# A change to a kernel

A Trainium2 kernel in raw Bass. Each change is traced through the code before it is run; then its result is given, and at the end why.

## The inputs

From the reference program:

~~~python
kernel_name = 'mk_gps_d1_gnn_r8_83e2a5'
~~~

The reference program's inputs, by name, type and shape:

~~~text
x: float32 [12500, 256]
src: int32 [200000]
dst: int32 [200000]
edge_weight: float32 [200000]
L0_gnn_weight: float32 [256, 256]
L0_mix_Wq: float32 [256, 256]
L0_mix_bq: float32 [256]
L0_mix_Wk: float32 [256, 256]
L0_mix_bk: float32 [256]
L0_mix_Wv: float32 [256, 256]
L0_mix_bv: float32 [256]
L0_mix_Wo: float32 [256, 256]
L0_mix_bo: float32 [256]
L0_mix_W1: float32 [256, 1024]
L0_mix_b1: float32 [1024]
L0_mix_W2: float32 [1024, 256]
L0_mix_b2: float32 [256]
L0_mix_ln1_g: float32 [256]
L0_mix_ln1_b: float32 [256]
L0_mix_ln2_g: float32 [256]
L0_mix_ln2_b: float32 [256]
L0_ffn_sW1: float32 [256, 256]
L0_ffn_sb1: float32 [256]
L0_ffn_sW2: float32 [256, 128]
L0_ffn_sb2: float32 [128]
L0_ffn_sW3: float32 [128, 256]
L0_ffn_sb3: float32 [256]
L0_ffn_eW1: float32 [4, 256, 128]
L0_ffn_eb1: float32 [4, 128]
L0_ffn_eW2: float32 [4, 128, 64]
L0_ffn_eb2: float32 [4, 64]
L0_ffn_eW3: float32 [4, 64, 256]
L0_ffn_eb3: float32 [4, 256]
L0_ffn_gW: float32 [256, 4]
L0_ffn_gb: float32 [4]
~~~

## The kernel

This version passes the check below. Parts that the changes do not touch are left out, as marked.

~~~python
from contextlib import ExitStack
import concourse.bass as bass
from concourse import mybir
ALU = mybir.AluOpType
ACT = mybir.ActivationFunctionType
AX = mybir.AxisListType
F32, BF16, I32 = mybir.dt.float32, mybir.dt.bfloat16, mybir.dt.int32
N, D, E = 12500, 256, 200000
T = 125
NT = N // T
P = 128
H2 = D // P
HEADS, DH = 8, 32
HPH = P // DH
RW = 3
FF = 1024
FC = FF // P
NE, EH2 = 4, 64
COLS = E // T
STREAMS = 4
SC = COLS // STREAMS
BODY = 4
TURNS = NT // BODY
RANKS = SC // (2 * TURNS)
HALF = RANKS // 2
BATCH = HALF * STREAMS
CH = 16
GROUPS = -(-((E + NT * (P - 1)) // P) // (2 * CH)) * 2
CHUNKS = GROUPS * CH
CPP = 16
CPART = CHUNKS // CPP
GROUP = CH * P
SLOTS = (GROUPS + 2) * GROUP
assert RANKS * 2 * TURNS == SC and SC * STREAMS == COLS and COLS * T == E and CPP * CPART == CHUNKS and CPART <= T
ZEROS = GROUP * RW // 2
LN_EPS = 1e-5
A_STEPS, B_STEPS, B_FRONT, E_STEPS, E_FRONT = 68, 80, 10, 46, 20
KVW = P + HPH
class Steps:
    def __init__(self, engine, sem, base=0):
        self.engine, self.sem, self.base, self.n = engine, sem, base, 0
    def then(self, instruction):
        self.n += 1
        instruction.then_inc(self.sem, 1)
        self.engine.wait_ge(self.sem, self.base + self.n)
def build(nc, x, src, dst, edge_weight, Wg, Wq, bq, Wk, bk, Wv, bv, Wo, bo, W1, b1, W2, b2, g1, be1, g2, be2,
          sW1, sb1, sW2, sb2, sW3, sb3, eW1, eb1, eW2, eb2, eW3, eb3, gW, gb, out):
    ctx = ExitStack()
    with ctx:
        def sb(name, shape, dt=F32):
            return ctx.enter_context(nc.sbuf_tensor(name, shape, dt))
        def sem(name):
            return ctx.enter_context(nc.semaphore(name))
        def sems(name, n):
            return [sem(f"{name}{i}") for i in range(n)]
        banks = [ctx.enter_context(nc.psum_tensor(f"bank{i}", [P, 512], F32)) for i in range(8)]
        support_d = nc.dram_tensor("support_rows", [N, D], F32, kind="Internal").ap()
        xn_d = nc.dram_tensor("xn_rows", [N, D], F32, kind="Internal").ap()
        q_d = nc.dram_tensor("q_phi", [NT, P, H2 * T], F32, kind="Internal").ap()
        table_d = nc.dram_tensor("edge_table", [SLOTS, RW], F32, kind="Internal").ap()
        binof_d = nc.dram_tensor("chunk_offsets", [CHUNKS], I32, kind="Internal").ap()
        wg = sb("wg", [P, H2, D])
        wq, wk, wv, wo = (sb(n, [P, H2, D]) for n in ("wq", "wk", "wv", "wo"))
        w1 = sb("w1", [P, H2, FF])
        w2 = sb("w2", [P, FC, D])
        sw1 = sb("sw1", [P, H2, D])
        sw2 = sb("sw2", [P, H2, P])
# ... lines 68 to 75 left out
        rows = {n: sb(n, [T, D]) for n in ("bkr", "bvr", "bor", "g1r", "be1r", "b2r", "g2r", "be2r", "sb3r")}
# ... lines 77 to 80 left out
        before = sb("before", [T, T], BF16)
# ... lines 82 to 84 left out
        kvb = sb("kvb", [P, H2, KVW])
# ... lines 86 to 90 left out
        PAIRS = CH // 2
        AHEAD = 4
        WORK = 54 * 1024 // 4
        work = sb("work", [P, WORK])
        acc_flat = acc[:, :, :].rearrange("p a b -> p (a b)")
        top = [0]
        def carve(shape, dt=F32, memory=work):
            words = 1
            for s in shape[1:]:
                words *= s
            words = words if dt != BF16 else -(-words // 2)
            a = memory[0:shape[0], top[0]:top[0] + words]
            top[0] += words
            assert top[0] <= memory.shape[1], top[0]
            if dt != F32:
                a = a.bitcast(dt)
            if len(shape) > 2:
                names = "abcd"[:len(shape) - 1]
                a = a.rearrange(f"p ({' '.join(names)}) -> p {' '.join(names)}",
                                **{k: s for k, s in zip(names, shape[1:])})
            return a
        src_i, dst_i = (carve([T, COLS], I32, acc_flat) for _ in range(2))
        wgt, grp, srcf = (carve([T, COLS], F32, acc_flat) for _ in range(3))
        iota_i = carve([T, P], I32, acc_flat)
        zeros = carve([GROUPS + 2, ZEROS], F32, acc_flat)
        hist = carve([T, STREAMS, NT], F32, acc_flat)
        total, chunks_f, nothing, first, cum, ended = (carve([T, NT], F32, acc_flat) for _ in range(6))
        chunks_i = carve([T, NT], I32, acc_flat)
        chunk_i, bin_i = (carve([CPART, CPP], I32, acc_flat) for _ in range(2))
        chunk_f, bin_f = (carve([CPART, CPP], F32, acc_flat) for _ in range(2))
        top[0] = 0
        rec = carve([T, COLS, RW])
# ... lines 123 to 125 left out
        slot_f = carve([T, BATCH])
        slot_i, slot_t = carve([T, BATCH], I32), carve([T, BATCH], I32)
        addr = [carve([T, BATCH], I32) for _ in range(2)]
        ring = [carve([T, BATCH, RW]) for _ in range(2)]
        ln, ln2 = carve([T, 16]), carve([T, 16])
        spread_top = top[0]
        qT = [carve([P, H2 * T]) for _ in range(2)]
        xr = [carve([T, D]) for _ in range(2)]
        xo = [carve([T, D]) for _ in range(2)]
        zr = carve([T, H2, HPH])
        at = carve([T, D])
        atT, x1T = carve([P, H2 * T]), carve([P, H2 * T])
        r1 = carve([T, D])
        x1 = [carve([T, D]) for _ in range(2)]
        r2 = carve([T, D])
        hT = carve([P, FC, T])
        top[0] = spread_top
        xnT, qb, qe = (carve([P, H2 * T]) for _ in range(3))
        qphi = [carve([P, H2 * T]) for _ in range(2)]
        top[0] = 0
        xt, xn, sup = ([carve([T, D], F32, acc_flat) for _ in range(2)] for _ in range(3))
        kb, ke, kphi = (carve([T, D], F32, acc_flat) for _ in range(3))
        vt = carve([T, H2, P + 1], F32, acc_flat)
        top[0] = 0
        rowbuf = [[carve([P, D]) for _ in range(CH)] for _ in range(2)]
# ... lines 151 to 177 left out
        stored = sems("stored", BODY)
        mix_in = sems("mix_in", BODY)
        sums_open, kvb_made, mix_used, b_step = sem("sums_open"), sem("kvb_made"), sem("mix_used"), sem("b_step")
        at_ps, at_made, atT_ps, atT_made, wo_ps, r1_made, x1_made, x1T_ps, x1T_made, h_ps, h_made, ff_ps, ff_read = (
            sem(n) for n in ("at_ps", "at_made", "atT_ps", "atT_made", "wo_ps", "r1_made", "x1_made", "x1T_ps",
                             "x1T_made", "h_ps", "h_made", "ff_ps", "ff_read"))
        var1_made, std1_made, var2_made, std2_made = (sem(n) for n in ("var1_made", "std1_made", "var2_made", "std2_made"))
# ... lines 185 to 193 left out
        def moments(steps, dve, source, stats):
            steps.then(dve.bn_stats(stats[:, 0:6], source))
            dve.sem_inc(gate, 1)
            steps.then(dve.bn_aggr(stats[:, 6:8], stats[:, 0:6]))
# ... lines 198 to 214 left out
        blocks += [(ew1[:, :, e, :], eW1[e].rearrange("(h p) n -> p h n", p=P)) for e in range(NE)]
        broadcasts = [(rows[n][:, :], d.partition_broadcast(T)) for n, d in
                      (("bkr", bk), ("bvr", bv), ("bor", bo), ("g1r", g1), ("be1r", be1), ("b2r", b2), ("g2r", g2),
                       ("be2r", be2), ("sb3r", sb3))] + [(gbr[:, :], gb.partition_broadcast(T))]
        n_loads = len(columns) + len(blocks) + len(broadcasts)
        with nc.Block() as block:
            @block.sync
            def _(sp):
                for a, d in ((src_i, src), (dst_i, dst), (wgt, edge_weight)):
                    sp.dma_start(a, d.rearrange("(p c) -> p c", p=T)).then_inc(edges_in, 16)
                for a, d in blocks + broadcasts:
                    sp.dma_start(a, d).then_inc(loads, 16)
                with nc.allow_non_contiguous_dma(reason="bias columns, once"):
                    for a, d in columns:
                        sp.dma_start(a, d).then_inc(loads, 16)
                for s, n in ((rank_next, 2), (x_used, 2), (sup_read, 1), (kv_read, 1), (kv_added, 1),
                             (stored[2], 48), (stored[3], 48), (mix_used, 2), (ff_read, 1),
                             (pair_ps, 2 * PAIRS), (acc_step, 2 * AHEAD), (l3_read, 1), (gate_read, 1),
                             (out_stored[0], 16), (out_stored[1], 16)):
                    sp.sem_inc(s, n)
                sp.wait_ge(loads, 16 * n_loads)
                sp.wait_ge(base_made, 1)
                sp.dma_start(binof_d.rearrange("(p c) -> p c", p=CPART), bin_i).then_inc(bins_out, 16)
                sp.wait_ge(bins_out, 16)
            @block.gpsimd
            def _(pool):
                pool.iota(iota_i, pattern=[[1, P]], base=0, channel_multiplier=0).then_inc(made, 1)
                pool.iota(chunk_i, pattern=[[1, CPP]], base=0, channel_multiplier=CPP).then_inc(made, 1)
                pool.iota(iota_n[:, :], pattern=[[1, T]], base=0, channel_multiplier=0,
                          allow_small_or_imprecise_dtypes=True).then_inc(pool_step, 1)
                pool.memset(zeros, 0.0).then_inc(made, 1)
                pool.memset(kvb[:, :, :], 0.0).then_inc(made, 1)
                pool.memset(ident[:, :], 0.0).then_inc(pool_step, 1)
                pool.memset(ones_b[:, :], 1.0).then_inc(pool_step, 1)
                pool.memset(ones_f[:, :], 1.0).then_inc(pool_step, 1)
                pool.memset(zero_b[:, :], 0.0).then_inc(pool_step, 1)
                pool.memset(tiebreak[:, :, :], 1.0).then_inc(pool_step, 1)
                pool.memset(eps[:, 0:1], LN_EPS).then_inc(pool_step, 1)
                pool.memset(eps[:, 1:2], -0.5).then_inc(pool_step, 1)
                pool.wait_ge(pool_step, 8)
                pool.affine_select(out=ident[:, :], in_=ident[:, :], compare_op=ALU.not_equal, fill=1.0, base=0,
                                   pattern=[[-1, P]], channel_multiplier=1).then_inc(pool_step, 1)
                pool.affine_select(out=before[:, :], in_=ones_b[:, 0:T], compare_op=ALU.is_gt, fill=0.0, base=0,
                                   pattern=[[1, T]], channel_multiplier=-1).then_inc(pool_step, 1)
                pool.affine_select(out=upto[:, :], in_=ones_b[:, 0:T], compare_op=ALU.is_ge, fill=0.0, base=0,
                                   pattern=[[-1, T]], channel_multiplier=1).then_inc(pool_step, 1)
                pool.affine_select(out=tiebreak[:, :, :], in_=tiebreak[:, :, :], compare_op=ALU.is_gt, fill=0.0,
                                   base=0, pattern=[[1, NE], [-1, NE]], channel_multiplier=0).then_inc(pool_step, 1)
                pool.wait_ge(made, 4)
                table_rows = table_d.rearrange("(p c) w -> p (c w)", p=GROUPS + 2)
                for k in range(2):
                    pool.dma_start(table_rows[:, k * ZEROS:(k + 1) * ZEROS], zeros).then_inc(scattered[k], 16)
                pool.wait_ge(pool_step, 12)
                for k in range(2):
                    pool.wait_ge(scattered[k], 16)
            MAGIC = 12582912.0
# ... lines 271 to 312 left out
            def _(pe):
                counts = banks[7][:, 0:STREAMS * NT]
                pe.sem_inc(hist_mm, 2)
                pe.wait_ge(pool_step, 12)
                pe.wait_ge(hist_hot, 1)
                pe.matmul(counts, zero_b[:, :], hot[0].rearrange("p k b -> p (k b)"), start=True, stop=False,
                          skip_group_check=True)
                with pe.Fori(0, SC // 2) as i:
                    for h in range(2):
                        pe.wait_ge(hist_hot, 2 * i + h + 1)
                        pe.matmul(counts, ones_b[:, :], hot[h].rearrange("p k b -> p (k b)"), start=False, stop=False,
                                  skip_group_check=True).then_inc(hist_mm, 1)
        ranks = banks[0][0:T, 0:STREAMS * NT]
        groups = grp_b.rearrange("p (k r) -> p k r", k=STREAMS)
        records = rec.rearrange("p (k r) w -> p k r w", k=STREAMS)
        def rank_hot(dve, r, h):
            dve.wait_ge(rank_next, r + 1)
            dve.tensor_tensor(hot[h], groups[:, :, bass.ds(r, 1)].to_broadcast([T, STREAMS, NT]),
                              iota_b[:, :].unsqueeze(1).to_broadcast([T, STREAMS, NT]), ALU.is_equal).then_inc(hot_made, 1)
        def rank_sum(dve, r, u):
            dve.wait_ge(rank_ps, r + 1)
            dve.tensor_tensor(prod, ranks.rearrange("p (k b) -> p k b", k=STREAMS), hot[u % 2],
                              ALU.mult).then_inc(rank_read, 1)
            dve.wait_ge(rank_read, r + 1)
            dve.tensor_reduce(slot_f[:, u * STREAMS:(u + 1) * STREAMS], prod, AX.X, ALU.add).then_inc(rank_step, 1)
        def rank_before(pe, r, h):
            pe.wait_ge(hot_made, r + 1)
            pe.matmul(ranks, before[:, :], hot[h].rearrange("p k b -> p (k b)"), start=False, stop=False,
                      skip_group_check=True).then_inc(rank_ps, 1)
        def rank_advance(pe, r, h):
            pe.wait_ge(rank_read, r + 1)
            pe.matmul(ranks, upto[:, :], hot[h].rearrange("p k b -> p (k b)"), start=False, stop=False,
                      skip_group_check=True).then_inc(rank_next, 1)
        def addresses(dve, turn, b, s):
            dve.wait_ge(rank_step, RANKS * turn + HALF * (b + 1))
            s.then(dve.tensor_copy(slot_i, slot_f))
            s.then(dve.tensor_scalar(slot_t, slot_i, P - 1, 4, ALU.bitwise_and, ALU.logical_shift_left))
            s.then(dve.scalar_tensor_tensor(slot_t, slot_i, -GROUP, slot_t, ALU.bitwise_and, ALU.bitwise_or))
            s.then(dve.tensor_scalar(slot_i, slot_i, 7, CH - 1, ALU.logical_shift_right, ALU.bitwise_and))
            dve.wait_ge(scattered[b], 16 * BATCH * turn + 16)
            dve.tensor_tensor(addr[b], slot_i, slot_t, ALU.bitwise_or).then_inc(addr_made, 1)
        def ring_records(act, turn, b):
            act.wait_ge(scattered[b], 16 * BATCH * turn + 16)
            act.sem_inc(gate, 1)
            act.copy(ring[b].rearrange("p (u k) w -> p k u w", u=HALF),
                     records[:, :, bass.ds(RANKS * turn + HALF * b, HALF), :]).then_inc(ring_made, 1)
        def scatter(pool, turn, b):
            pool.wait_ge(addr_made, 2 * turn + b + 1)
            pool.wait_ge(ring_made, 2 * turn + b + 1)
            pool.sem_inc(pool_go, 1)
            for c in range(BATCH):
                pool.indirect_dma_start(table_d, bass.IndirectOffsetOnAxis(addr[b][:, c:c + 1], 0), ring[b][:, c, :],
                                        None).then_inc(scattered[b], 16)
        kv_sum = [banks[1][:, 0:P + 1], banks[2][:, 0:P + 1]]
        with nc.Block() as block:
            @block.sync
            def _(sp):
                with sp.Fori(0, TURNS) as i:
                    for j in range(BODY):
                        sp.wait_ge(x_used, BODY * i + j + 1)
                        sp.dma_start(xt[j % 2], x[bass.ds((BODY * i + j) * T, T), :]).then_inc(x_in[j], 16)
            @block.gpsimd
            def _(pool):
                with pool.Fori(0, TURNS) as i:
                    for b in range(2):
                        scatter(pool, i, b)
# ... lines 379 to 421 left out
            def _(act):
                with act.Fori(0, TURNS) as i:
                    for j in range(BODY):
                        t = BODY * i + j
                        if j % 2 == 0:
                            ring_records(act, i, j // 2)
                        act.wait_ge(xT_ps, t + 1)
                        act.copy(xnT, banks[3][:, 0:H2 * T]).then_inc(xnT_made, 1)
                        act.wait_ge(km_made, t + 1)
                        act.activation(ke, ke, ACT.Exp).then_inc(ke_made, 1)
                        act.wait_ge(q_ps, t + 1)
                        for m in range(H2):
                            mm = act.activation(qb[:, m * T:(m + 1) * T], banks[6][:, m * T:(m + 1) * T], ACT.Identity,
                                                bias=bqc[:, m:m + 1])
                        mm.then_inc(qb_made, 1)
                        act.wait_ge(stored[(j + 2) % BODY], 48 * i + 48)
                        act.wait_ge(sup_ps, t + 1)
                        act.copy(sup[j % 2], banks[4][0:T, 0:D]).then_inc(sup_read, 1)
                        act.wait_ge(qm_made, t + 1)
                        act.activation(qe, qe, ACT.Exp).then_inc(qe_made, 1)
                        act.wait_ge(sup_read, t + 2)
                        act.dma_start(support_d[bass.ds(t * T, T), :], sup[j % 2]).then_inc(stored[j], 16)
                        act.dma_start(xn_d[bass.ds(t * T, T), :], xn[j % 2]).then_inc(stored[j], 16)
                        act.wait_ge(qphi_made, t + 1)
                        act.dma_start(q_d[bass.ds(t, 1)].rearrange("t p c -> (t p) c"), qphi[j % 2]).then_inc(stored[j], 16)
                for j in range(BODY):
                    act.wait_ge(stored[j], 48 * (TURNS + (j >= 2)))
            @block.vector
            def _(dve):
                dve.memset(vt[:, :, P:P + 1], 1.0)
                dve.wait_ge(sums_open, 1)
                with dve.Fori(0, TURNS) as i:
                    a = Steps(dve, a_step, A_STEPS * i)
                    for j in range(BODY):
                        t, r = BODY * i + j, RANKS * i + 2 * j
# ... lines 457 to 459 left out
                        rsqrt_newton(a, dve, ln)
                        dve.wait_ge(stored[(j + 2) % BODY], 48 * i + 48)
                        dve.tensor_scalar(xn[j % 2], xt[j % 2], ln[:, 6:7], ln[:, 8:9], ALU.subtract,
                                          ALU.mult).then_inc(xn_made, 1)
                        dve.wait_ge(xn_made, t + 1)
                        dve.sem_inc(x_used, 1)
                        rank_sum(dve, r, 2 * j % HALF)
                        rank_hot(dve, r + 1, 1)
                        dve.wait_ge(kv_ps, t + 1)
                        dve.wait_ge(kv_added, t + 1)
                        a.then(dve.tensor_tensor(kb, banks[5][0:T, 0:D], rows["bkr"][:, :], ALU.add))
                        dve.tensor_scalar(ke, kb, 0.0, None, ALU.min).then_inc(km_made, 1)
                        dve.tensor_tensor(vt[:, :, 0:P], banks[5][0:T, D:2 * D].rearrange("p (f c) -> p f c", f=H2),
                                          rows["bvr"][:, :].rearrange("p (f c) -> p f c", f=H2), ALU.add).then_inc(kv_read, 1)
                        dve.wait_ge(ke_made, t + 1)
                        dve.wait_ge(kv_read, t + 2)
                        dve.scalar_tensor_tensor(kphi, kb, 0.0, ke, ALU.max, ALU.add).then_inc(kphi_made, 1)
                        dve.wait_ge(qb_made, t + 1)
                        dve.tensor_scalar(qe, qb, 0.0, None, ALU.min).then_inc(qm_made, 1)
                        rank_sum(dve, r + 1, 2 * j % HALF + 1)
                        dve.wait_ge(qe_made, t + 1)
                        dve.scalar_tensor_tensor(qphi[j % 2], qb, 0.0, qe, ALU.max, ALU.add).then_inc(qphi_made, 1)
                        if j % 2:
                            addresses(dve, i, j // 2, a)
                    assert a.n == A_STEPS, a.n
                dve.wait_ge(kv_added, NT + 1)
                for f in range(H2):
                    for h in range(HPH):
                        q = slice(h * DH, (h + 1) * DH)
                        dve.tensor_copy(kvb[q, f, q], kv_sum[f][q, q]).then_inc(kvb_made, 1)
                        dve.tensor_copy(kvb[q, f, P + h:P + h + 1], kv_sum[f][q, P:P + 1]).then_inc(kvb_made, 1)
        with nc.Block() as block:
            @block.sync
            def _(sp):
                def load(i, j):
                    t = BODY * i + j
                    sp.wait_ge(mix_used, t + 1)
                    sp.dma_start(qT[j % 2], q_d[bass.ds(t, 1)].rearrange("t p c -> (t p) c")).then_inc(mix_in[j], 16)
                    sp.dma_start(xr[j % 2], xn_d[bass.ds(t * T, T), :]).then_inc(mix_in[j], 16)
                    sp.dma_start(xo[j % 2], x[bass.ds(t * T, T), :]).then_inc(mix_in[j], 16)
                with sp.Fori(0, TURNS) as i:
                    for j in range(BODY):
                        load(i, j)
            @block.gpsimd
            def _(pool):
                with pool.Fori(TURNS, 2 * TURNS) as i:
                    for b in range(2):
                        scatter(pool, i, b)
                for b in range(2):
                    pool.wait_ge(scattered[b], 16 * BATCH * 2 * TURNS + 16)
            attn = banks[1][0:T, 0:H2 * KVW]
            @block.tensor
            def _(pe):
                def attend(i, j):
                    pe.wait_ge(mix_in[j], 48 * i + 48)
                    for f in range(H2):
                        mm = pe.matmul(attn[:, f * KVW:(f + 1) * KVW], qT[j % 2][:, f * T:(f + 1) * T], kvb[:, f, :],
                                       start=True, stop=True)
                    mm.then_inc(at_ps, 1)
                def turn_attention(t):
                    pe.wait_ge(at_made, t + 1)
                    for f in range(H2):
                        mm = pe.transpose(banks[2][:, f * T:(f + 1) * T], at[:, f * P:(f + 1) * P], ident[0:T, 0:T])
                    mm.then_inc(atT_ps, 1)
                def project(t):
                    pe.wait_ge(atT_made, t + 1)
                    for f in range(H2):
                        mm = pe.matmul(banks[3][0:T, 0:D], atT[:, f * T:(f + 1) * T], wo[:, f, :], start=f == 0,
                                       stop=f == H2 - 1)
                    mm.then_inc(wo_ps, 1)
                def turn_x1(t, j):
                    pe.wait_ge(x1_made, t + 1)
                    for f in range(H2):
                        mm = pe.transpose(banks[4][:, f * T:(f + 1) * T], x1[j % 2][:, f * P:(f + 1) * P],
                                          ident[0:T, 0:T])
                    mm.then_inc(x1T_ps, 1)
                def widen(t, c):
                    if c == 0:
                        pe.wait_ge(x1T_made, t + 1)
                        pe.wait_ge(ff_read, t + 1)
                    for m in range(c * FC // 2, (c + 1) * FC // 2):
                        for f in range(H2):
                            mm = pe.matmul(banks[5 + c][:, m % 4 * T:(m % 4 + 1) * T], w1[:, f, m * P:(m + 1) * P],
                                           x1T[:, f * T:(f + 1) * T], start=f == 0, stop=f == H2 - 1)
                    mm.then_inc(h_ps, 1)
                def narrow(t):
                    pe.wait_ge(h_made, t + 1)
                    for m in range(FC):
                        mm = pe.matmul(banks[7][0:T, 0:D], hT[:, m, :], w2[:, m, :], start=m == 0, stop=m == FC - 1)
                    mm.then_inc(ff_ps, 1)
                def turn(i, last=False):
                    for j in range(BODY):
                        t, r = BODY * i + j, RANKS * (i + TURNS) + 2 * j
                        front = not (last and j == BODY - 1)
                        n = (i, j + 1) if j < BODY - 1 else (i + 1, 0)
                        rank_before(pe, r, 0)
                        if front:
                            attend(*n)
                        widen(t, 0)
                        rank_advance(pe, r, 0)
                        if front:
                            turn_attention(t + 1)
                        widen(t, 1)
                        rank_before(pe, r + 1, 1)
                        if front:
                            project(t + 1)
                        narrow(t)
                        rank_advance(pe, r + 1, 1)
                        if front:
                            turn_x1(t + 1, j + 1)
                pe.wait_ge(kvb_made, 4 * HPH)
                attend(0, 0)
                turn_attention(0)
                project(0)
                turn_x1(0, 0)
                with pe.Fori(0, TURNS - 1) as i:
                    turn(i)
                turn(TURNS - 1, last=True)
            @block.scalar
            def _(act):
                def copies(t):
                    act.wait_ge(atT_ps, t + 1)
                    act.copy(atT, banks[2][:, 0:H2 * T]).then_inc(atT_made, 1)
                def hidden(t, c):
                    act.wait_ge(h_ps, 2 * t + c + 1)
                    for m in range(c * FC // 2, (c + 1) * FC // 2):
                        mm = act.activation(hT[:, m, :], banks[5 + c][:, m % 4 * T:(m % 4 + 1) * T], ACT.Relu,
                                            bias=b1c[:, m:m + 1])
                    if c:
                        mm.then_inc(h_made, 1)
                def x1_copy(t):
                    act.wait_ge(x1T_ps, t + 1)
                    act.copy(x1T, banks[4][:, 0:H2 * T]).then_inc(x1T_made, 1)
                def turn(i, last=False):
                    for j in range(BODY):
                        t = BODY * i + j
                        front = not (last and j == BODY - 1)
                        if j % 2 == 0:
                            ring_records(act, i + TURNS, j // 2)
                        hidden(t, 0)
                        if front:
                            copies(t + 1)
                        hidden(t, 1)
                        if front:
                            deviation(t + 1, var1_made, std1_made, ln)
                            x1_copy(t + 1)
                        deviation(t, var2_made, std2_made, ln2)
                def deviation(t, variance, made, stats):
                    act.wait_ge(variance, t + 1)
                    act.activation(stats[:, 9:10], stats[:, 7:8], ACT.Sqrt, bias=eps[:, 0:1]).then_inc(made, 1)
                copies(0)
                deviation(0, var1_made, std1_made, ln)
                x1_copy(0)
                with act.Fori(0, TURNS - 1) as i:
                    turn(i)
                turn(TURNS - 1, last=True)
            @block.vector
            def _(dve):
                def normalise(b, i, j):
                    t = BODY * i + j
                    dve.wait_ge(at_ps, t + 1)
                    halves = attn.rearrange("p (f c) -> p f c", f=H2)
                    b.then(dve.tensor_scalar(zr, halves[:, :, P:KVW], 1e-6, None, ALU.add))
                    b.then(dve.reciprocal(zr, zr))
                    for f in range(H2):
                        mm = dve.tensor_tensor(at[:, f * P:(f + 1) * P].rearrange("p (h e) -> p h e", h=HPH),
                                               halves[:, f, 0:P].rearrange("p (h e) -> p h e", h=HPH),
                                               zr[:, f, :].unsqueeze(2).to_broadcast([T, HPH, DH]), ALU.mult)
                    mm.then_inc(at_made, 1)
                def first_norm(b, i, j):
                    t = BODY * i + j
                    b.then(dve.tensor_tensor(xr[j % 2], xr[j % 2], rows["bor"][:, :], ALU.add))
                    dve.wait_ge(wo_ps, t + 1)
                    b.then(dve.tensor_tensor(r1, banks[3][0:T, 0:D], xr[j % 2], ALU.add))
                    moments(b, dve, r1, ln)
                    dve.sem_inc(var1_made, 1)
                    dve.wait_ge(std1_made, t + 1)
                    b.then(dve.reciprocal(ln[:, 8:9], ln[:, 9:10]))
                    b.then(dve.tensor_scalar(r1, r1, ln[:, 6:7], ln[:, 8:9], ALU.subtract, ALU.mult))
                    b.then(dve.tensor_tensor(r1, r1, rows["g1r"][:, :], ALU.mult))
                    b.then(dve.tensor_tensor(x1[j % 2], r1, rows["be1r"][:, :], ALU.add))
                    dve.sem_inc(x1_made, 1)
                def second_norm(b, i, j):
                    t = BODY * i + j
                    dve.wait_ge(x1T_ps, t + 1)
                    b.then(dve.tensor_tensor(x1[j % 2], x1[j % 2], rows["b2r"][:, :], ALU.add))
                    b.then(dve.tensor_tensor(xo[j % 2], xo[j % 2], rows["be2r"][:, :], ALU.add))
                    dve.wait_ge(ff_ps, t + 1)
                    dve.tensor_tensor(r2, banks[7][0:T, 0:D], x1[j % 2], ALU.add).then_inc(ff_read, 1)
                    dve.wait_ge(ff_read, t + 2)
                    moments(b, dve, r2, ln2)
                    dve.sem_inc(var2_made, 1)
                    dve.wait_ge(std2_made, t + 1)
                    b.then(dve.reciprocal(ln2[:, 8:9], ln2[:, 9:10]))
                    b.then(dve.tensor_scalar(r2, r2, ln2[:, 6:7], ln2[:, 8:9], ALU.subtract, ALU.mult))
                    b.then(dve.tensor_tensor(r2, r2, rows["g2r"][:, :], ALU.mult))
                    b.then(dve.tensor_tensor(acc_flat[:, bass.ds(t * D, D)], r2, xo[j % 2], ALU.add))
                    dve.sem_inc(mix_used, 1)
                def turn(i, last=False):
                    b = Steps(dve, b_step, B_FRONT + B_STEPS * i)
                    for j in range(BODY):
                        t, r = BODY * i + j, RANKS * (i + TURNS) + 2 * j
                        front = not (last and j == BODY - 1)
                        n = (i, j + 1) if j < BODY - 1 else (i + 1, 0)
                        rank_hot(dve, r, 0)
                        if front:
                            normalise(b, *n)
                        rank_sum(dve, r, 2 * j % HALF)
                        rank_hot(dve, r + 1, 1)
                        if front:
                            first_norm(b, *n)
                        rank_sum(dve, r + 1, 2 * j % HALF + 1)
                        second_norm(b, i, j)
                        if j % 2:
                            addresses(dve, i + TURNS, j // 2, b)
                    assert last or b.n == B_STEPS, b.n
                b = Steps(dve, b_step)
                normalise(b, 0, 0)
                first_norm(b, 0, 0)
                assert b.n == B_FRONT, b.n
                with dve.Fori(0, TURNS - 1) as i:
                    turn(i)
                turn(TURNS - 1, last=True)
        products = [banks[b][0:T, :] for b in range(AHEAD)]
        with nc.Block() as block:
            @block.sync
            def _(sp):
                sp.dma_start(binof, binof_d.rearrange("(a c) -> a c", a=1)).then_inc(bins_in, 16)
                table_groups = table_d.rearrange("(g p c) w -> g p (c w)", p=P, c=CH)
                def load(g, h):
                    sp.dma_start(recs[h].rearrange("p c w -> p (c w)"),
                                 table_groups[bass.ds(g, 1)].rearrange("g p c -> (g p) c")).then_inc(recs_in[h], 16)
                load(0, 0)
                load(1, 1)
                with sp.Fori(0, GROUPS // 2) as i:
                    for h in range(2):
                        sp.wait_ge(recs_used, 2 * i + h + 1)
                        load(2 * i + h + 2, h)
                for h in range(2):
                    sp.wait_ge(recs_in[h], 16 * (GROUPS // 2 + 1))
            @block.gpsimd
            def _(pool):
                with pool.Fori(0, GROUPS // 2) as i:
                    for h in range(2):
                        for q in range(4):
                            if q == 0:
                                pool.wait_ge(gidx_made, 2 * i + h + 1)
                            pool.wait_ge(pair_ps, PAIRS * (2 * i + h) + 2 * q + 2)
                            pool.sem_inc(pool_go, 1)
                            for c in range(4 * q, 4 * q + 4):
                                pool.indirect_dma_start(rowbuf[h][c], None, support_d,
                                                        bass.IndirectOffsetOnAxis(gidx[h][:, c:c + 1], 0)
                                                        ).then_inc(landed[4 * h + q], 16)
            @block.tensor
            def _(pe):
                with pe.Fori(0, GROUPS // 2) as i:
                    for h in range(2):
                        g = 2 * i + h
                        for p in range(PAIRS):
                            if p % 2 == 0:
                                pe.wait_ge(landed[4 * h + p // 2], 64 * i + 64)
                            pe.wait_ge(onehot_made, PAIRS * g + p + 1)
                            pe.wait_ge(acc_step, CH * g + 2 * p + 2)
                            for c in range(2):
                                mm = pe.matmul(products[p % AHEAD][:, c * D:(c + 1) * D], onehot[p % AHEAD][:, c, :],
                                               rowbuf[h][2 * p + c], start=True, stop=True)
                            mm.then_inc(pair_ps, 1)
# ... lines 727 to 760 left out
        with nc.Block() as block:
            @block.sync
            def _(sp):
                with sp.Fori(0, NT // 2) as i:
                    for h in range(2):
                        sp.wait_ge(res_made, 2 * i + h + 1)
                        sp.dma_start(out[bass.ds((2 * i + h) * T, T), :], res[h]).then_inc(out_stored[h], 16)
                for h in range(2):
                    sp.wait_ge(out_stored[h], 16 * (NT // 2) + 16)
            @block.gpsimd
            def _(pool):
                with pool.Fori(0, NT) as t:
                    pool.wait_ge(var_made, t + 1)
                    pool.tensor_tensor(lne[:, 8:9], lne[:, 9:10], eps[:, 1:2], ALU.pow).then_inc(rstd_made, 1)
            @block.tensor
            def _(pe):
                def turn_y(t, h):
# ... lines 778 to 780 left out
                    mm.then_inc(yT_ps, 1)
                def first(t):
                    pe.wait_ge(yT_made, t + 1)
                    pe.wait_ge(gate_read, t + 1)
# ... lines 785 to 829 left out
            def _(act):
                def copy_y(t):
                    act.wait_ge(yT_ps, t + 1)
                    act.copy(yT, banks[0][:, 0:H2 * T]).then_inc(yT_made, 1)
                def hidden(t):
                    act.wait_ge(l1_ps, t + 1)
                    for m in range(H2):
                        act.activation(s1T[:, m, :], banks[2][:, m * T:(m + 1) * T], ACT.Relu, bias=sb1c[:, m:m + 1])
                    for e in range(NE):
                        mm = act.activation(e1T[:, e, :], banks[3][:, e * T:(e + 1) * T], ACT.Relu, bias=eb1c[:, e:e + 1])
                    mm.then_inc(l1_made, 1)
                    act.wait_ge(gexp_go, 2 * t + 1)
                    act.activation(soft, soft, ACT.Exp).then_inc(gexp_made, 1)
                    act.wait_ge(l2_ps, t + 1)
                    act.activation(s2T, banks[2][:, H2 * T:(H2 + 1) * T], ACT.Relu, bias=sb2c[:, 0:1])
                    for e in range(NE):
                        mm = act.activation(e2T[0:EH2, e, :], banks[4][0:EH2, e * T:(e + 1) * T], ACT.Relu,
                                            bias=eb2c[:, e:e + 1])
                    mm.then_inc(l2_made, 1)
                    act.wait_ge(gexp_go, 2 * t + 2)
                    act.activation(soft, soft, ACT.Exp).then_inc(gexp_made, 1)
                copy_y(0)
                hidden(0)
                with act.Fori(0, NT // 2 - 1) as i:
                    for h in range(2):
                        copy_y(2 * i + h + 1)
                        hidden(2 * i + h + 1)
                copy_y(NT - 1)
                hidden(NT - 1)
            @block.vector
            def _(dve):
                def norm(e, t, h):
                    row = acc_flat[:, bass.ds(t * D, D)]
                    moments(e, dve, row, lne)
                    dve.tensor_scalar(lne[:, 9:10], lne[:, 7:8], LN_EPS, None, ALU.add).then_inc(var_made, 1)
                    dve.wait_ge(rstd_made, t + 1)
                    dve.tensor_scalar(yn[h], row, lne[:, 6:7], lne[:, 8:9], ALU.subtract, ALU.mult).then_inc(yn_made, 1)
                    dve.wait_ge(yn_made, t + 1)
                def route(e, t, h):
# ... lines 869 to 871 left out
                    e.then(dve.tensor_reduce(gstat[:, 0:1], logit, AX.X, ALU.max))
                    dve.tensor_scalar(soft, logit, gstat[:, 0:1], None, ALU.subtract).then_inc(gexp_go, 1)
                    dve.wait_ge(gexp_made, 2 * t + 1)
                    e.then(dve.tensor_reduce(gstat[:, 1:2], soft, AX.X, ALU.add))
# ... lines 876 to 885 left out
                    e.then(dve.tensor_reduce(gstat[:, 0:1], logit, AX.X, ALU.max))
                    dve.tensor_scalar(soft, logit, gstat[:, 0:1], None, ALU.subtract).then_inc(gexp_go, 1)
                    dve.wait_ge(gexp_made, 2 * t + 2)
                    e.then(dve.tensor_tensor(soft, soft, chosen, ALU.mult))
# ... lines 890 to 920 left out
_INS = ["x", "src", "dst", "edge_weight", "L0_gnn_weight", "L0_mix_Wq", "L0_mix_bq", "L0_mix_Wk", "L0_mix_bk",
# ... lines 922 to 925 left out
_OUTS = [((N, D), "float32")]
def kernel(**inputs):
# ... lines 928 to 933 left out
    for name in _INS:
        a = _np.ascontiguousarray(inputs[name])
        arrays[f"in_{name}_dram"] = a
        args.append(nc.dram_tensor(f"in_{name}_dram", a.shape, _mybir.dt.from_np(a.dtype), kind="ExternalInput").ap())
    for i, (shape, dtype) in enumerate(_OUTS):
        dt = _mybir.dt.from_np(_np.dtype(dtype))
        args.append(nc.dram_tensor(f"out_{i}_dram", shape, dt, kind="ExternalOutput").ap())
# ... lines 941 to 944 left out
~~~

## The check

Each version is built for the chip and then run in the instruction-level simulator with its race detector on. The run must end, and the outputs must be finite and agree with the reference within bounds. A version can fail by a data race, a semaphore race, a deadlock, NaN or inf, wrong values, a read of memory that it has not written, or a refusal by the build. The simulator fills memory that was never written with NaN and refuses most reads of bytes that still belong to an earlier tile.

## Change 1, to the kernel above

~~~diff
--- before.py
+++ after.py
@@ -34,14 +34,16 @@
 assert RANKS * 2 * TURNS == SC and SC * STREAMS == COLS and COLS * T == E and CPP * CPART == CHUNKS and CPART <= T
 ZEROS = GROUP * RW // 2
 LN_EPS = 1e-5
-A_STEPS, B_STEPS, B_FRONT, E_STEPS, E_FRONT = 68, 80, 10, 46, 20
+A_STEPS, B_STEPS, B_FRONT, B_BACK, E_STEPS, E_FRONT = 68, 80, 10, 8, 46, 20
 KVW = P + HPH
 class Steps:
     def __init__(self, engine, sem, base=0):
         self.engine, self.sem, self.base, self.n = engine, sem, base, 0
-    def then(self, instruction):
+    def issue(self, instruction):
         self.n += 1
         instruction.then_inc(self.sem, 1)
+    def then(self, instruction):
+        self.issue(instruction)
         self.engine.wait_ge(self.sem, self.base + self.n)
 def build(nc, x, src, dst, edge_weight, Wg, Wq, bq, Wk, bk, Wv, bv, Wo, bo, W1, b1, W2, b2, g1, be1, g2, be2,
           sW1, sb1, sW2, sb2, sW3, sb3, eW1, eb1, eW2, eb2, eW3, eb3, gW, gb, out):
@@ -129,9 +131,9 @@
         ring = [carve([T, BATCH, RW]) for _ in range(2)]
         ln, ln2 = carve([T, 16]), carve([T, 16])
         spread_top = top[0]
-        qT = [carve([P, H2 * T]) for _ in range(2)]
-        xr = [carve([T, D]) for _ in range(2)]
-        xo = [carve([T, D]) for _ in range(2)]
+        qT = [carve([P, H2 * T]) for _ in range(BODY)]
+        xr = [carve([T, D]) for _ in range(BODY)]
+        xo = [carve([T, D]) for _ in range(BODY)]
         zr = carve([T, H2, HPH])
         at = carve([T, D])
         atT, x1T = carve([P, H2 * T]), carve([P, H2 * T])
@@ -228,7 +230,7 @@
                     for a, d in columns:
                         sp.dma_start(a, d).then_inc(loads, 16)
                 for s, n in ((rank_next, 2), (x_used, 2), (sup_read, 1), (kv_read, 1), (kv_added, 1),
-                             (stored[2], 48), (stored[3], 48), (mix_used, 2), (ff_read, 1),
+                             (stored[2], 48), (stored[3], 48), (mix_used, BODY), (ff_read, 1),
                              (pair_ps, 2 * PAIRS), (acc_step, 2 * AHEAD), (l3_read, 1), (gate_read, 1),
                              (out_stored[0], 16), (out_stored[1], 16)):
                     sp.sem_inc(s, n)
@@ -329,10 +331,11 @@
             dve.wait_ge(rank_next, r + 1)
             dve.tensor_tensor(hot[h], groups[:, :, bass.ds(r, 1)].to_broadcast([T, STREAMS, NT]),
                               iota_b[:, :].unsqueeze(1).to_broadcast([T, STREAMS, NT]), ALU.is_equal).then_inc(hot_made, 1)
-        def rank_sum(dve, r, u):
+        def rank_product(dve, r, u):
             dve.wait_ge(rank_ps, r + 1)
             dve.tensor_tensor(prod, ranks.rearrange("p (k b) -> p k b", k=STREAMS), hot[u % 2],
                               ALU.mult).then_inc(rank_read, 1)
+        def rank_reduce(dve, r, u):
             dve.wait_ge(rank_read, r + 1)
             dve.tensor_reduce(slot_f[:, u * STREAMS:(u + 1) * STREAMS], prod, AX.X, ALU.add).then_inc(rank_step, 1)
         def rank_before(pe, r, h):
@@ -463,7 +466,8 @@
                                           ALU.mult).then_inc(xn_made, 1)
                         dve.wait_ge(xn_made, t + 1)
                         dve.sem_inc(x_used, 1)
-                        rank_sum(dve, r, 2 * j % HALF)
+                        rank_product(dve, r, 2 * j % HALF)
+                        rank_reduce(dve, r, 2 * j % HALF)
                         rank_hot(dve, r + 1, 1)
                         dve.wait_ge(kv_ps, t + 1)
                         dve.wait_ge(kv_added, t + 1)
@@ -476,7 +480,8 @@
                         dve.scalar_tensor_tensor(kphi, kb, 0.0, ke, ALU.max, ALU.add).then_inc(kphi_made, 1)
                         dve.wait_ge(qb_made, t + 1)
                         dve.tensor_scalar(qe, qb, 0.0, None, ALU.min).then_inc(qm_made, 1)
-                        rank_sum(dve, r + 1, 2 * j % HALF + 1)
+                        rank_product(dve, r + 1, 2 * j % HALF + 1)
+                        rank_reduce(dve, r + 1, 2 * j % HALF + 1)
                         dve.wait_ge(qe_made, t + 1)
                         dve.scalar_tensor_tensor(qphi[j % 2], qb, 0.0, qe, ALU.max, ALU.add).then_inc(qphi_made, 1)
                         if j % 2:
@@ -494,9 +499,9 @@
                 def load(i, j):
                     t = BODY * i + j
                     sp.wait_ge(mix_used, t + 1)
-                    sp.dma_start(qT[j % 2], q_d[bass.ds(t, 1)].rearrange("t p c -> (t p) c")).then_inc(mix_in[j], 16)
-                    sp.dma_start(xr[j % 2], xn_d[bass.ds(t * T, T), :]).then_inc(mix_in[j], 16)
-                    sp.dma_start(xo[j % 2], x[bass.ds(t * T, T), :]).then_inc(mix_in[j], 16)
+                    sp.dma_start(qT[j], q_d[bass.ds(t, 1)].rearrange("t p c -> (t p) c")).then_inc(mix_in[j], 16)
+                    sp.dma_start(xr[j], xn_d[bass.ds(t * T, T), :]).then_inc(mix_in[j], 16)
+                    sp.dma_start(xo[j], x[bass.ds(t * T, T), :]).then_inc(mix_in[j], 16)
                 with sp.Fori(0, TURNS) as i:
                     for j in range(BODY):
                         load(i, j)
@@ -513,7 +518,7 @@
                 def attend(i, j):
                     pe.wait_ge(mix_in[j], 48 * i + 48)
                     for f in range(H2):
-                        mm = pe.matmul(attn[:, f * KVW:(f + 1) * KVW], qT[j % 2][:, f * T:(f + 1) * T], kvb[:, f, :],
+                        mm = pe.matmul(attn[:, f * KVW:(f + 1) * KVW], qT[j][:, f * T:(f + 1) * T], kvb[:, f, :],
                                        start=True, stop=True)
                     mm.then_inc(at_ps, 1)
                 def turn_attention(t):
@@ -533,17 +538,16 @@
                         mm = pe.transpose(banks[4][:, f * T:(f + 1) * T], x1[j % 2][:, f * P:(f + 1) * P],
                                           ident[0:T, 0:T])
                     mm.then_inc(x1T_ps, 1)
-                def widen(t, c):
-                    if c == 0:
-                        pe.wait_ge(x1T_made, t + 1)
-                        pe.wait_ge(ff_read, t + 1)
-                    for m in range(c * FC // 2, (c + 1) * FC // 2):
+                def widen(t, chunks):
+                    for m in chunks:
                         for f in range(H2):
-                            mm = pe.matmul(banks[5 + c][:, m % 4 * T:(m % 4 + 1) * T], w1[:, f, m * P:(m + 1) * P],
+                            mm = pe.matmul(banks[5 + m // 4][:, m % 4 * T:(m % 4 + 1) * T], w1[:, f, m * P:(m + 1) * P],
                                            x1T[:, f * T:(f + 1) * T], start=f == 0, stop=f == H2 - 1)
-                    mm.then_inc(h_ps, 1)
+                        if m % 4 == 3:
+                            mm.then_inc(h_ps, 1)
                 def narrow(t):
                     pe.wait_ge(h_made, t + 1)
+                    pe.wait_ge(ff_read, t + 1)
                     for m in range(FC):
                         mm = pe.matmul(banks[7][0:T, 0:D], hT[:, m, :], w2[:, m, :], start=m == 0, stop=m == FC - 1)
                     mm.then_inc(ff_ps, 1)
@@ -555,14 +559,16 @@
                         rank_before(pe, r, 0)
                         if front:
                             attend(*n)
-                        widen(t, 0)
-                        rank_advance(pe, r, 0)
+                        pe.wait_ge(x1T_made, t + 1)
+                        widen(t, range(0, 4))
                         if front:
                             turn_attention(t + 1)
-                        widen(t, 1)
-                        rank_before(pe, r + 1, 1)
+                        widen(t, range(4, 6))
                         if front:
                             project(t + 1)
+                        rank_advance(pe, r, 0)
+                        widen(t, range(6, 8))
+                        rank_before(pe, r + 1, 1)
                         narrow(t)
                         rank_advance(pe, r + 1, 1)
                         if front:
@@ -590,12 +596,14 @@
                 def x1_copy(t):
                     act.wait_ge(x1T_ps, t + 1)
                     act.copy(x1T, banks[4][:, 0:H2 * T]).then_inc(x1T_made, 1)
-                def turn(i, last=False):
+                def turn(i, first=False, last=False):
                     for j in range(BODY):
                         t = BODY * i + j
                         front = not (last and j == BODY - 1)
                         if j % 2 == 0:
                             ring_records(act, i + TURNS, j // 2)
+                        if not (first and j == 0):
+                            deviation(t - 1, var2_made, std2_made, ln2)
                         hidden(t, 0)
                         if front:
                             copies(t + 1)
@@ -603,16 +611,17 @@
                         if front:
                             deviation(t + 1, var1_made, std1_made, ln)
                             x1_copy(t + 1)
-                        deviation(t, var2_made, std2_made, ln2)
                 def deviation(t, variance, made, stats):
                     act.wait_ge(variance, t + 1)
                     act.activation(stats[:, 9:10], stats[:, 7:8], ACT.Sqrt, bias=eps[:, 0:1]).then_inc(made, 1)
                 copies(0)
                 deviation(0, var1_made, std1_made, ln)
                 x1_copy(0)
-                with act.Fori(0, TURNS - 1) as i:
+                turn(0, first=True)
+                with act.Fori(1, TURNS - 1) as i:
                     turn(i)
                 turn(TURNS - 1, last=True)
+                deviation(NT - 1, var2_made, std2_made, ln2)
             @block.vector
             def _(dve):
                 def normalise(b, i, j):
@@ -626,60 +635,75 @@
                                                halves[:, f, 0:P].rearrange("p (h e) -> p h e", h=HPH),
                                                zr[:, f, :].unsqueeze(2).to_broadcast([T, HPH, DH]), ALU.mult)
                     mm.then_inc(at_made, 1)
-                def first_norm(b, i, j):
+                def first_norm(b, i, j, between=None):
                     t = BODY * i + j
-                    b.then(dve.tensor_tensor(xr[j % 2], xr[j % 2], rows["bor"][:, :], ALU.add))
                     dve.wait_ge(wo_ps, t + 1)
-                    b.then(dve.tensor_tensor(r1, banks[3][0:T, 0:D], xr[j % 2], ALU.add))
+                    b.then(dve.tensor_tensor(r1, banks[3][0:T, 0:D], xr[j], ALU.add))
                     moments(b, dve, r1, ln)
                     dve.sem_inc(var1_made, 1)
+                    if between:
+                        between()
                     dve.wait_ge(std1_made, t + 1)
                     b.then(dve.reciprocal(ln[:, 8:9], ln[:, 9:10]))
                     b.then(dve.tensor_scalar(r1, r1, ln[:, 6:7], ln[:, 8:9], ALU.subtract, ALU.mult))
                     b.then(dve.tensor_tensor(r1, r1, rows["g1r"][:, :], ALU.mult))
                     b.then(dve.tensor_tensor(x1[j % 2], r1, rows["be1r"][:, :], ALU.add))
                     dve.sem_inc(x1_made, 1)
-                def second_norm(b, i, j):
-                    t = BODY * i + j
+                def second_moments(b, t, j):
                     dve.wait_ge(x1T_ps, t + 1)
-                    b.then(dve.tensor_tensor(x1[j % 2], x1[j % 2], rows["b2r"][:, :], ALU.add))
-                    b.then(dve.tensor_tensor(xo[j % 2], xo[j % 2], rows["be2r"][:, :], ALU.add))
+                    b.issue(dve.tensor_tensor(x1[j % 2], x1[j % 2], rows["b2r"][:, :], ALU.add))
+                    b.then(dve.tensor_tensor(xo[j], xo[j], rows["be2r"][:, :], ALU.add))
                     dve.wait_ge(ff_ps, t + 1)
                     dve.tensor_tensor(r2, banks[7][0:T, 0:D], x1[j % 2], ALU.add).then_inc(ff_read, 1)
                     dve.wait_ge(ff_read, t + 2)
                     moments(b, dve, r2, ln2)
                     dve.sem_inc(var2_made, 1)
+                def second_norm(b, t, j):
                     dve.wait_ge(std2_made, t + 1)
                     b.then(dve.reciprocal(ln2[:, 8:9], ln2[:, 9:10]))
                     b.then(dve.tensor_scalar(r2, r2, ln2[:, 6:7], ln2[:, 8:9], ALU.subtract, ALU.mult))
                     b.then(dve.tensor_tensor(r2, r2, rows["g2r"][:, :], ALU.mult))
-                    b.then(dve.tensor_tensor(acc_flat[:, bass.ds(t * D, D)], r2, xo[j % 2], ALU.add))
+                    b.then(dve.tensor_tensor(acc_flat[:, bass.ds(t * D, D)], r2, xo[j], ALU.add))
                     dve.sem_inc(mix_used, 1)
-                def turn(i, last=False):
-                    b = Steps(dve, b_step, B_FRONT + B_STEPS * i)
+                def turn(i, first=False, last=False):
+                    b = Steps(dve, b_step, B_FRONT + B_STEPS * i - (0 if first else B_BACK))
                     for j in range(BODY):
                         t, r = BODY * i + j, RANKS * (i + TURNS) + 2 * j
                         front = not (last and j == BODY - 1)
+                        back = not (first and j == 0)
                         n = (i, j + 1) if j < BODY - 1 else (i + 1, 0)
                         rank_hot(dve, r, 0)
+                        if back:
+                            second_moments(b, t - 1, (j - 1) % BODY)
                         if front:
                             normalise(b, *n)
-                        rank_sum(dve, r, 2 * j % HALF)
+                        rank_product(dve, r, 2 * j % HALF)
+                        if front:
+                            b.issue(dve.tensor_tensor(xr[n[1]], xr[n[1]], rows["bor"][:, :], ALU.add))
+                        rank_reduce(dve, r, 2 * j % HALF)
+                        if back:
+                            second_norm(b, t - 1, (j - 1) % BODY)
                         rank_hot(dve, r + 1, 1)
                         if front:
-                            first_norm(b, *n)
-                        rank_sum(dve, r + 1, 2 * j % HALF + 1)
-                        second_norm(b, i, j)
+                            first_norm(b, *n, between=lambda: rank_product(dve, r + 1, 2 * j % HALF + 1))
+                        else:
+                            rank_product(dve, r + 1, 2 * j % HALF + 1)
+                        rank_reduce(dve, r + 1, 2 * j % HALF + 1)
                         if j % 2:
                             addresses(dve, i + TURNS, j // 2, b)
-                    assert last or b.n == B_STEPS, b.n
+                    assert last or b.n == B_STEPS - B_BACK * first, b.n
+                    return b
                 b = Steps(dve, b_step)
                 normalise(b, 0, 0)
+                b.then(dve.tensor_tensor(xr[0], xr[0], rows["bor"][:, :], ALU.add))
                 first_norm(b, 0, 0)
                 assert b.n == B_FRONT, b.n
-                with dve.Fori(0, TURNS - 1) as i:
+                turn(0, first=True)
+                with dve.Fori(1, TURNS - 1) as i:
                     turn(i)
-                turn(TURNS - 1, last=True)
+                b = turn(TURNS - 1, last=True)
+                second_moments(b, NT - 1, (NT - 1) % BODY)
+                second_norm(b, NT - 1, (NT - 1) % BODY)
         products = [banks[b][0:T, :] for b in range(AHEAD)]
         with nc.Block() as block:
             @block.sync
~~~

### Trace

1. The hunks in order.
 - Constants: `B_BACK = 8` is new. `Steps` gains `issue`, which increments without waiting; `then` is `issue` plus the wait.
 - `qT`, `xr`, `xo` go from two to `BODY` = 4 buffers in `work`. The `mix_used` credit goes from 2 to 4.
 - `rank_sum` is split into `rank_product` (bank 0, `prod`, `rank_read`) and `rank_reduce` (`slot_f`, `rank_step`). Phase A calls the two back to back.
 - The loads and `attend` index by `j`.
 - `widen` takes a range of chunks (banks 5 and 6, `h_ps`). The `ff_read` wait moves to `narrow`. The tensor turn is reordered.
 - Scalar: `deviation` on `var2_made` moves to the next trip; turn 0 is peeled.
 - Vector: `second_norm` is split and runs one trip late. The `xr` + `bor` add leaves `first_norm` and becomes `b.issue` inside the turn. Turn 0 is peeled with `first=True`.

2. Space. From `spread_top` the mix carve is 1000 + 1024 + 1024 + 8 + 256 + 500 + 256 + 512 + 256 + 1000 = 5836 words of 13824. Before it stand `rec` (4800), the small tiles (208) and lines 123 to 125, which are left out, so the total cannot be formed. The enlarged `qT` and `xr` lie over phase A's `qb`, `qe` and `qphi`. Phase A's scalar queue ends with `act.wait_ge(stored[j], 48 * (TURNS + (j >= 2)))`, so those stores have landed before this block.

3. Loads. `mix_used` starts at 4, so t = 0..3 pass `sp.wait_ge(mix_used, t + 1)` at once into four separate buffers. Load 4 needs 5, which is `second_norm` of t = 0. By then `attend(0)`, the add into `r1` and the last read of `xo[0]` are complete. In a middle trip, load 50 needs 51, which is t = 46 done and the same index 2. Each `mix_in[j]` has one load group in flight at a time, so 48*i + 48 can be met only by its own group. Closed.

4. Does the step count still agree? Per tile: `normalise` 2, the `xr` add 1, `first_norm` 7, `second_moments` 4, `second_norm` 4, which is 18. Four tiles plus two `addresses` of 4 give 80 = `B_STEPS`. Turn 0 lacks one back part: 72 = 80 - 8. The front outside the loop is 2 + 1 + 7 = 10. Turn 1 has base 10 + 80 - 8 = 82 = 10 + 72. All counts are right. The lambda is called within its own trip, so `r` and `j` are current.

5. Tensor hazards. `widen` increments `h_ps` at m = 3 and m = 7, two per tile, matching `2 * t + c + 1`. Without `ff_read`, are banks 5 and 6 free? `narrow(t - 1)` has already waited `h_made` at t on the same queue, and that follows all reads by `hidden(t - 1)`. Can `hT` be overwritten under `narrow(t - 1)`? `h_ps` for t is raised by a later matmul, and the Trainium skill's TensorE page states that matmuls complete in program order. Bank 7 is guarded by `pe.wait_ge(ff_read, t + 1)` in `narrow`: the initial 1 plus t reads. `project` on bank 3 waits `atT_made`, which follows `normalise(t + 1)`, after the waited read of `r1` for t. Bank 0 alternates through `rank_ps` and `rank_read` as before.

6. Deadlock? In trip t the vector engine waits `ff_ps` at t, which is `narrow(t - 1)` of the tensor trip before. That needs `ff_read` at t, met in vector trip t - 1. `attend(t + 1)` and `widen` chunks 0 to 3 precede `turn_attention`, which needs `normalise`. `copies(t + 1)` follows `hidden(t, 0)` and the deviation for t - 1, whose variance was already made in `second_moments`. `rank_product(r + 1)` inside `first_norm` needs `rank_before(r + 1)`, which needs `rank_hot(r + 1)`, issued before `first_norm`. `narrow` then needs only `hidden(t, 1)`. In the last trip the final `deviation(NT - 1)` matches the final `second_moments`. No cycle appears.

7. `issue` in `second_moments`: the add into `x1` is issued and the add into `xo` uses `then`. The wait is for the count of both, so neither can be missed. `r2` reads `x1` after that. Closed.

8. `issue` of `xr` in the turn: which wait covers it before `r1` reads it? Middle trip, t = 50: `b.issue(... xr[3] ...)`, `rank_reduce`, then `second_norm(b, 49, 1)`, whose first `b.then(dve.reciprocal(...))` waits for a count that includes the issue. `first_norm` reads `xr[3]` afterwards. That is ordered.

9. First trip: `turn(0, first=True)`, j = 0. `back = not (first and j == 0)` is False, so `second_norm` does not run. The vector sequence is: `normalise(b, 0, 1)`; `rank_product(r)`; `b.issue` writing `xr[1]`; `rank_reduce`; `rank_hot(r + 1, 1)`; then `dve.wait_ge(wo_ps, 2)` and `b.then(dve.tensor_tensor(r1, banks[3][0:T, 0:D], xr[1], ALU.add))`. No wait on `b_step` stands between the write of `xr[1]` and its read.

10. Do the waits in between cover it indirectly? `rank_read` at r + 1 is raised by `rank_product`, issued before the `xr` add. `rank_next` at r + 2 is met by the initial 2 plus the r earlier advances. `wo_ps` at 2 is `project(1)`, which follows `atT_made`, `atT_ps` and `at_made`, raised in `normalise` before the `xr` add; `project(1)` also precedes `rank_before(r + 1)` on the tensor queue, so `hot_made` of the later `rank_hot` does not feed it. None follows the add's completion. The wait inside the reading `then` comes after the read.

11. Does vector order alone order it? The Trainium skill's VectorE page warns that the pipeline drain does not make a same-engine read after write safe without a semaphore. It also reports that one intervening vector instruction removed the stale read when measured, and `rank_reduce` and `rank_hot` do intervene. The values may therefore come out right, but no semaphore orders the pair, and a detector that follows semaphores sees a write and a read of `xr[1]` unordered.

12. Remaining: `prod` is rewritten by `rank_product(r + 1)` after `rank_reduce(r)` has read it. In trip 0 the waited `moments` instructions, issued after the reduce on the in-order queue, stand between. `x1` reuse at distance two follows the `ff_read` wait. `ln2` is consumed in the trip that makes it. The last trip has no front, so no `xr` issue is left open.

13. Weighing: counts, slots, banks and waits agree everywhere else. The one fault is the first peeled trip, where the `xr[1]` add is issued without a wait and the covering `second_norm` is skipped. It lies on every schedule. The forecast is a data race on `xr[1]` within the vector engine; the doubt is whether program order with two instructions between is accepted.

Verdict before the run: it fails with a data race (chance of passing: 12 in 100).

### Result

The version failed with a data race.

~~~text
RaceCondition: Single-core race (core 0)
READ(work) without proper synchronization with prior op WRITE(work) which is DVE instruction #3443, but this READ is only synchronized with DVE instructions through #3442.
Prior Instruction I-2295 : DVE TensorTensor out=[dt.float32@work_set+7864:[[13824, 125], [1, 256]]] in=[dt.float32@work_set+7864:[[13824, 125], [1, 256]], dt.float32@bor_set:[[256, 125], [1, 256]]] op=AluOpType.add  update:S[b_step]++1
Current Instruction I-2301 : DVE TensorTensor wait:S[wo_ps]>=2 out=[dt.float32@work_set+10420:[[13824, 125], [1, 256]]] in=[dt.float32@bank3_set:[[512, 125], [1, 256]], dt.float32@work_set+7864:[[13824, 125], [1, 256]]] op=AluOpType.add  update:S[b_step]++1
~~~

## Trying a fix

Step 9 found it: I-2295 (#3443) is the issued `xr[1]` add at work+7864 and I-2301 the `r1` add reading it, synchronized only through #3442. A wait on `b_step` must cover the add where `back` is False; other trips have `second_norm`.

~~~diff
--- before.py
+++ after.py
@@ -680,5 +680,6 @@
                         rank_product(dve, r, 2 * j % HALF)
                         if front:
-                            b.issue(dve.tensor_tensor(xr[n[1]], xr[n[1]], rows["bor"][:, :], ALU.add))
+                            add_bias = b.issue if back else b.then
+                            add_bias(dve.tensor_tensor(xr[n[1]], xr[n[1]], rows["bor"][:, :], ALU.add))
                         rank_reduce(dve, r, 2 * j % HALF)
                         if back:
~~~

In the peeled trip with no back part, `then` waits for the count that includes the `xr[1]` add before `first_norm` reads it. `then` and `issue` both count one, so 72 and 80 steps stand, and the vector engine waits only for its own instruction. No space changes. The remaining risk is a second fault behind the first, in later trips or the last one, though their waits trace as ordered. Chance of passing: 88 in 100.

The patched version passed the check.

The run confirms that the peeled trip now passes the check with its counts intact; the patched version was not run on a chip. The patch cures the fault by making the `xr[1]` add of turn 0, j = 0, wait at once. It keeps `issue` in every other trip. A wait on `b_step` at the head of `first_norm`, before `r1` is formed, is another place to mend.

## Why change 1 failed

The rule, which the message itself bears out, is that a wait or an explicit drain must stand between a write and its reader, on the same engine too. The wait must cover the completion of the write, or of a later compute instruction on the same in-order vector queue. Before the change the `bor` add stood in `first_norm` as a `b.then`, so its own wait on `b_step` stood before the add into `r1`.

For the chip: the Trainium skill's VectorE page says that same-engine order does not make a read after write safe, yet one intervening vector instruction removed the stale read when measured. `rank_reduce` and `rank_hot` intervene, so harm there is unclear.

The trace in hindsight. The forecast of the trace was right. Steps 9 and 10 decided it, and both hold. The result settles the doubt in step 13: the check does not accept program order with instructions between.

Recounted: 18 steps a tile, 72 in turn 0, base 82, 5836 words of mix carve. Step 2 left the space total open because of left-out lines. The offset 7864 of `xr[1]` in the message puts `spread_top` at 7864 - 1000 - 256 = 6608, so the mix carve ends at 12444 of 13824 words. Step 11 left the chip's behaviour open, and the result does not settle that.

To carry over. When a waited step on one engine becomes an unwaited issue covered by some later step's wait, check the peeled first and last trips, where the covering step may be skipped.
